# A change to a kernel

A Trainium2 kernel in raw Bass. Each change is traced through the code before it is run; then its result is given, and at the end why.

## The kernel

This version passes the check below. Parts that the changes do not touch are left out, as marked.

~~~python
import numpy as np
import concourse.bass as bass
# ... lines 3 to 8 stand in the diff
U32 = mybir.dt.uint32
ALU = mybir.AluOpType
ACT = mybir.ActivationFunctionType
AX = mybir.AxisListType.X
P = 128
BATCH, SEQ, D = 2, 1024, 256
TOK = BATCH * SEQ
KT = D // P
NT = TOK // P
BLK = 512
NB = TOK // BLK
TPB = BLK // P
E = 8
HEADS, DH = 16, 64
NCH = HEADS * DH // P
NQ = SEQ // P
HG = 4
NHG = HEADS // HG
UNITS = NQ * NHG
# ... lines 28 to 31 left out
LROW = P - 1 + SEQ
PAR = {}
_at = 0
for _n, _w in (("w0", 2), ("b0", 2), ("g0", 2), ("b1", 2), ("g1", 2), ("gn", 2), ("go", 2), ("qs", 1),
               ("ks", 1), ("nk", 1), ("nab", 16), ("nv", 1), ("b2", 1)):
# ... lines 37 to 41 left out
MOE = [dict(mt=1, sh=2, pair=True, top=2), dict(mt=4, sh=4, pair=True, top=1),
       dict(mt=8, sh=0, pair=False, top=2)]
NBLK = [TOK * m["top"] // SB + E - 1 for m in MOE[:2]]
ETILES = (3, 2)
assert sum(ETILES) * P == CAP
SLOTS = [NBLK[0] * SB, NBLK[1] * SB, E * CAP]
NTAB = max(NBLK) + 1
# ... lines 49 to 55 stand in the diff
    blocks = NBLK[l] if l < 2 else E * len(ETILES)
    return NB * MOE[l]["sh"] + blocks * MOE[l]["mt"]
def build(nc, A):
    ctx = ExitStack()
    with ctx:
        def sb(name, shape, dt=F32):
            return ctx.enter_context(nc.sbuf_tensor(name, shape, dt))
        def sem(name):
            return ctx.enter_context(nc.semaphore(name))
        xT = sb("xT", [P, KT, TOK])
        cst = sb("cst", [P, C_END])
        par = sb("par", [P, PAR_END])
        wbuf = [sb(f"wbuf{i}", [P, 4096]) for i in range(2)]
        wsh = sb("wsh", [P, 3072])
# ... lines 70 to 82 stand in the diff
        bits = sb("bits", [P, BITS // 2 * STEP], I32)
        put_i = sb("put_i", [P, 2 * NT], U32)
        get_i = sb("get_i", [P, 2 * NT], U32)
        btab = sb("btab", [P, NTAB], I32)
        ps = ctx.enter_context(nc.psum_tensor("ps", [P, 8 * BLK], F32))
        def bank(i, n=BLK):
            return ps[:, i * BLK:i * BLK + n]
# ... lines 90 to 113 left out
        cmpb = sb("cmpb", [P, P], BF16)
        cmpc = sb("cmpc", [P, (STEP - 1) * P], BF16)
        stdc, rstd = [sm(928, 4), sm(1136, 4)], [sm(932, 4), sm(1140, 4)]
        qs8, knull, kn1, kn2 = sm(936, 1), sm(937, 2), sm(939, 1), sm(940, 1)
# ... lines 118 to 126 left out
        vsel = sm(1216, 2 * HEADS)
        pnull = sb("pnull", [P, BATCH * NQ * HEADS])
        yT = TA[:, 0:KT * TOK].rearrange("p (k t) -> p k t", k=KT)
        aT = TA[:, KT * TOK:2 * KT * TOK].rearrange("p (k t) -> p k t", k=KT)
# ... lines 131 to 137 left out
        zrow = PB[:, 6912:6912 + D]
        ablk = [TA[:, 12288:16384].rearrange("p (c t) -> p c t", c=NCH),
                PB[:, 4096:8192].rearrange("p (c t) -> p c t", c=NCH)]
# ... lines 141 to 145 left out
        lnb = [lout, wsh[:, 0:1024].rearrange("p (k t) -> p k t", k=KT)]
# ... lines 147 to 149 left out
        lrow = PB[0:HEADS, 5664:5664 + LROW]
        qraw = [wbuf[0][:, c * BLK:(c + 1) * BLK] for c in range(8)] + [wbuf[1][:, c * BLK:(c + 1) * BLK] for c in (0, 5, 6, 7)]
        qsq = [wbuf[1][:, (1 + i) * BLK:(2 + i) * BLK] for i in range(2)]
        qout = [wbuf[1][:, (3 + i) * BLK:(4 + i) * BLK] for i in range(2)]
        wqk = PB[:, 4096:4096 + KT * 9 * P].rearrange("p (k m) -> p k m", k=KT)
        wv = PB[:, 6400:6400 + KT * DH].rearrange("p (k m) -> p k m", k=KT)
        bsel = PB[0:18, 6528:6528 + 9 * P]
# ... lines 157 to 162 stand in the diff
        pnT = wsh[:, 768:1024]
# ... lines 164 to 170 stand in the diff
                for l in range(3)]
        ys_d = [nc.dram_tensor(f"slots_out{l}", (SLOTS[l], D), F32, kind="Internal").ap() for l in range(3)]
        p_d = nc.dram_tensor("null_prob", (HEADS, TOK), F32, kind="Internal").ap()
        pr_d = nc.dram_tensor("null_share", (HEADS, TOK), F32, kind="Internal").ap()
        r_d = nc.dram_tensor("attn_rden", (HEADS, TOK), F32, kind="Internal").ap()
        const_in = sem("const_in")
        relw_in = sem("relw_in")
        wsh_in = sem("wsh_in")
        ln_src, ln_mean, ln_xc, ln_sq = sem("ln_src"), sem("ln_mean"), sem("ln_xc"), sem("ln_sq")
        ln_var, ln_std, ln_rstd, ln_bc, ln_out = (sem("ln_var"), sem("ln_std"), sem("ln_rstd"), sem("ln_bc"),
                                                  sem("ln_out"))
        silu_done, w1_done, w2_done, rows_done, rows_out = (sem("silu_done"), sem("w1_done"), sem("w2_done"),
                                                            sem("rows_done"), sem("rows_out"))
        logits_done, top_diff, top_exp = sem("logits_done"), sem("top_diff"), sem("top_exp")
        ge_ready, ge_count = sem("ge_ready"), sem("ge_count")
        tie_ready, tie_count = sem("tie_ready"), sem("tie_count")
        rank_ready, rank_count = sem("rank_ready"), sem("rank_count")
        score_done, rows_in, zeroed = sem("score_done"), sem("rows_in"), sem("zeroed")
        M = []
        for l in range(3):
# ... lines 191 to 195 left out
            M.append({n: sem(f"m{l}_{n}") for n in names})
        got_in = [sem(f"got_in{i}") for i in range(RING)]
        GOT = [16 * (NT // RING) * sum(m["top"] for m in MOE[:l]) for l in range(3)]
        dchain, cap_chain, att_chain = sem("dve_chain"), sem("cap_chain"), sem("att_chain")
        q_sqfree, q_tr, q_rnT = sem("q_sqfree"), sem("q_tr"), sem("q_rnT")
        pool_init = sem("pool_init")
        qkv_w_in, wout_in = sem("qkv_w_in"), sem("wout_in")
        q_mm, q_copied, q_sq, q_n2, q_std, q_rn, q_rb, q_norm = (
            sem("q_mm"), sem("q_copied"), sem("q_sq"), sem("q_n2"), sem("q_std"), sem("q_rn"), sem("q_rb"),
            sem("q_norm"))
        q_out = [sem("q_out0"), sem("q_out1")]
        v_mm, v_done, lrev_done = sem("v_mm"), sem("v_done"), sem("lrev_done")
        nk_sq, nk_mm, nk_std, nk_done = sem("nk_sq"), sem("nk_mm"), sem("nk_std"), sem("nk_done")
# ... lines 209 to 223 stand in the diff
        LN_REL, LN_QKV, LN_PROJ = 0, 4, 8
        def lane(i):
            return i % 2 if i < LN_QKV else 0
        class Blocks:
            def __init__(self, l):
                if l < 2:
                    self.nw = (4, 2)[l]
                    self.blocks = [dict(nt=SB // P, w=i, row=i * SB, fresh=True) for i in range(self.nw)]
                    self.turns, self.rest = divmod(NBLK[l], self.nw)
# ... lines 233 to 241 left out
        def wslot(l, w):
            return wbuf[w // 2][:, w % 2 * 2048:(w % 2 + 1) * 2048] if l == 0 else wbuf[w]
# ... lines 244 to 248 left out
        for qt in range(NQ):
            EV.append(_e)
            _e += NHG * 2 * len(groups(qt))
        EV_B = _e
        TR_B = 2 * EV_B
        def tr_index(u, h, g):
            qt, hg = divmod(u, NHG)
            n = len(groups(qt))
            return 2 * EV[qt] + (hg * HG + h) * n + g
        TB = (4, 5, 2, 3, 0, 1)
        def tr_bank(u, h, g):
            return TB[(h * len(groups(u // NHG)) + g) % len(TB)]
        def ev_engine(u, h, g):
            return (h * len(groups(u // NHG)) + g) % 2
        def ev_index(u, h, g):
            qt, hg = divmod(u, NHG)
            n = len(groups(qt))
            return EV[qt] + hg * 2 * n + (h * n + g) // 2
# ... lines 267 to 269 left out
        def _(sp):
            def zero_slots(l):
                n = SLOTS[l] // P
                sp.dma_start(xs_d[l][0:SLOTS[l], :].rearrange("(p n) d -> p n d", n=n),
                             zrow.unsqueeze(1).broadcast_to((P, n, D))).then_inc(zeroed, 16)
# ... lines 275 to 283 left out
            def shared_weights(l):
                sp.dma_start(wsh[:, 0:wcols(MOE[l]["sh"], True)], A[f"wsh{l}"]).then_inc(wsh_in, 16)
            def blocks(l):
                m, bl, src, mt, ss = M[l], BL[l], A[f"wexp{l}"], MOE[l]["mt"], NB * MOE[l]["sh"]
                ncol = wcols(mt, MOE[l]["pair"])
                def weights(it, k):
                    w = k % bl.n if l < 2 else bl.blocks[k]["w"]
                    if l < 2:
                        ex = sp.value_load(btab[0:1, bass.ds(it * bl.n + k, 1)], min_val=0, max_val=E - 1)
                    else:
                        ex = it * 2 + w
                    sp.dma_start(wslot(l, w)[:, 0:ncol], src[bass.ds(ex, 1)].rearrange("a p n -> (a p) n"))\
                      .then_inc(m[f"w{w}"], 16)
                def load(it, k):
                    b = bl.blocks[k]
                    sp.dma_start(rin[k % 2][:, 0:b["nt"], :],
                                 xs_d[l][bass.ds(it * bl.rows_turn + b["row"], b["nt"] * P), :]
# ... lines 301 to 323 left out
                if l < 2:
                    for k in range(2, bl.n):
                        step(first, k, k)
                    with sp.Fori(1, bl.turns) as it:
# ... lines 328 to 331 left out
                else:
# ... lines 333 to 335 left out
                    with sp.Fori(1, bl.turns) as it:
# ... lines 337 to 348 left out
                sp.dma_start(dst, src).then_inc(qkv_w_in, 16)
            sp.wait_ge(M[1]["acc"], NB)
            for h in range(HEADS):
                sp.dma_start(TA[:, h * SEQ:(h + 1) * SEQ],
                             bass.AP(l_d.tensor, h * LROW, [[1, P], [1, SEQ]])).then_inc(toep_in, 16)
            for b in range(NB):
# ... lines 355 to 370 stand in the diff
                for u in range(UNITS):
                    qt, hg = divmod(u, NHG)
                    if hg == 0 and 1 <= qt < NQ - 1:
                        sp.wait_ge(sim_done, (b * UNITS + qt * NHG) * HG)
                        load_q(qt + 1)
                    sp.wait_ge(o_copied, b * UNITS + u + 1)
                    sp.dma_start(o_d[:, hg * 2:hg * 2 + 2, bass.ds(b * SEQ + qt * P, P)], obuf[u % 2][:, :, :])\
                      .then_inc(o_out[u % 2], 16)
                    sp.dma_start(d_d[hg * HG:(hg + 1) * HG, bass.ds(b * SEQ + qt * P, P)],
                                 dbuf[u % 2][DH:DH + 1, :].rearrange("a (h q) -> a h q", h=HG))\
                      .then_inc(o_out[u % 2], 16)
                for i in range(2):
                    sp.wait_ge(o_out[i], (b + 1) * (UNITS * 16))
# ... lines 384 to 386 left out
            def load_scale(b):
                for par_ in range(2):
                    for j in range(2):
                        sp.dma_start(rden[j][par_ * 64:par_ * 64 + 64, :, :],
                                     bass.AP(r_d.tensor, (par_ + 8 * j) * TOK + b * BLK,
                                             [[0, 64], [2 * TOK, 4], [1, BLK]])).then_inc(scale_in, 16)
            sp.dma_start(dcmp, d_d.rearrange("h (a t) -> (h a) t", a=8)).then_inc(den_in, 16)
            sp.wait_ge(pn_cp, 1)
# ... lines 395 to 410 stand in the diff
                    load_ab(b)
                if b:
                    sp.wait_ge(ab_scaled, b)
                load_scale(b)
            sp.wait_ge(proj_mm, NB)
            blocks(2)
# ... lines 417 to 420 left out
        def _(pe):
            mm = nc.tensor.matmul
            def mean_pe(i, src):
                pe.wait_ge(ln_src, i + 1)
                for k in range(KT):
                    last = mm(bank(3 * lane(i)), meanm, src[:, k, :], start=(k == 0), stop=(k == KT - 1))
                last.then_inc(ln_mean, 1)
            def var_pe(i):
                pe.wait_ge(ln_sq, i + 1)
                for t in range(TPB):
                    for k in range(KT):
                        last = mm(bank(3 * lane(i) + 1)[:, t:t + 1], sq[lane(i)][:, k, t * P:(t + 1) * P], meanm[:, 0:1],
                                  start=(k == 0), stop=(k == KT - 1))
                last.then_inc(ln_var, 1)
            def spread_pe(i):
                pe.wait_ge(ln_rstd, i + 1)
                for t in range(TPB):
                    last = mm(bank(3 * lane(i) + 2)[:, t * P:(t + 1) * P],
                              rstd[lane(i)][:, t:t + 1].broadcast_to((P, P)), ident, start=True, stop=True)
                last.then_inc(ln_bc, 1)
            def relpos_pe(r):
                n = r // 4
                for b in range(2):
# ... lines 444 to 450 left out
                    elif n == 0:
                        pe.wait_ge(silu_done, b + 1)
                        for mt_ in range(KT):
                            for k in range(KT):
                                last = mm(bank(3 * b + 2 * mt_), w1sb[:, k * D + mt_ * P:k * D + (mt_ + 1) * P],
                                          louts[b][:, k, :], start=(k == 0), stop=(k == KT - 1))
                        last.then_inc(w1_done, 1)
                    else:
                        pe.wait_ge(silu_done, 2 + b + 1)
                        for k in range(KT):
                            last = mm(bank(3 * b + 1)[0:HEADS, :], w2sb[:, k * HEADS:(k + 1) * HEADS], louts[b][:, k, :],
# ... lines 462 to 467 left out
            def logits_pe(l, src):
                for t in range(NT):
                    o = bank(7)[:, t * E:(t + 1) * E]
                    for k in range(KT):
                        last = mm(o, src[:, k, t * P:(t + 1) * P], wrt[:, (l * KT + k) * E:(l * KT + k + 1) * E],
                                  start=(k == 0), stop=(k == KT - 1 and l > 0))
                    if l == 0:
                        b = t * P // SEQ
                        last = mm(o, cond[0:64, b:b + 1].broadcast_to((64, P)), wg[0:64, :], start=False, stop=True)
                last.then_inc(logits_done, 1)
            def ranks_pe(l, n):
                for i in range(2):
                    pe.wait_ge(rank_ready, n * 2 + i + 1)
                    mm(bank(7)[:, 0:P], ones_bf[:, :] if i == 0 else tri_bf[:, :], cmpb[:, :], start=True, stop=True)\
# ... lines 482 to 522 left out
            def blocks_pe(l):
# ... lines 524 to 563 left out
                base = NB * MOE[l]["sh"]
# ... lines 565 to 590 left out
            mm(bank(5)[:, 0:1], b64, kn1, start=True, stop=True).then_inc(nk_mm, 1)
# ... lines 592 to 603 left out
            def n2_mm(b, c):
                pe.wait_ge(q_sq, b * 9 + c + 1)
                for t in range(TPB):
                    o = bank(5)[:, (t * 9 + c) * 2:(t * 9 + c) * 2 + 2]
                    last = mm(o, qsq[c % 2][:, t * P:(t + 1) * P], sel2, start=True, stop=True)
                last.then_inc(q_n2 if c == 8 else q_sqfree, 1)
            def spread_norm(b, c):
# ... lines 611 to 615 left out
                mm(bank(6 + n % 2), bsel[:, c * P:(c + 1) * P], rnT, start=True, stop=True).then_inc(q_rb, 1)
# ... lines 617 to 621 left out
            for b in range(NB):
                pe.wait_ge(ln_out, LN_QKV + b + 1)
                nxt = LN_QKV + b + 1
                for c in range(9):
# ... lines 626 to 631 left out
                    for k in range(KT):
                        last = mm(bank(3 + n % 2), wqk[:, k, c * P:(c + 1) * P], (lrev if c == 8 else lnb[b % 2])[:, k, :],
# ... lines 634 to 654 left out
                for t in range(TPB):
                    for k in range(KT):
                        last = mm(bank(1)[:, t * DH:(t + 1) * DH], lrev[:, k, t * P:(t + 1) * P], wv[:, k, :],
# ... lines 658 to 663 left out
            pe.wait_ge(nk_done, 2)
            with pe.Fori(0, BATCH) as b:
                ub = b * UNITS
                def left(u, banks):
                    last = {}
                    for h in range(HG):
                        for g in range(len(groups(u // NHG))):
                            if tr_bank(u, h, g) in banks:
                                last[ev_engine(u, h, g)] = ev_index(u, h, g) + 1
                    for e in sorted(last):
                        pe.wait_ge(evac[e], b * EV_B + last[e])
# ... lines 675 to 684 stand in the diff
                        if u * HG + h >= 2:
# ... lines 686 to 697 stand in the diff
                for u in range(UNITS):
                    qt, hg = divmod(u, NHG)
                    n = 0
                    done = []
                    for h in range(HG):
                        pe.wait_ge(exp_done, (ub + u) * HG + h + 1)
                        for g, (k0, k1) in enumerate(groups(qt)):
# ... lines 705 to 707 left out
                            if n == 2:
                                pe.wait_ge(added, (ub + u + 1) * HG)
# ... lines 710 to 715 left out
                    if u + 1 < UNITS:
                        sims(u + 1)
                    for e in range(2):
                        pe.wait_ge(evac[e], b * EV_B + EV[qt] + (hg + 1) * 2 * len(groups(qt)))
                    if u >= 1:
                        pe.wait_ge(o_copied, ub + u)
                    for kt in range(qt + 1):
                        last = mm(bank(6)[0:DH + 1, :], vcur[:, (NQ - 1 - qt + kt) * (DH + 1):(NQ - qt + kt) * (DH + 1)],
                           probT[:, kt, :, :].rearrange("p h q -> p (h q)"), start=(kt == 0), stop=(kt == qt))
                    last.then_inc(av_done, 1)
            pe.wait_ge(pn_done, BATCH * UNITS)
            for b in range(BATCH):
                last = nc.tensor.transpose(bank(0)[:, b * P:(b + 1) * P], pnull[:, b * P:(b + 1) * P], ident)
            last.then_inc(pn_tr, 1)
            pe.wait_ge(wout_in, 16)
            for c in range(NCH):
                last = mm(bank(1)[0:HEADS, 0:D], vsel[:, HEADS - 2 - 2 * c:2 * HEADS - 2 - 2 * c], wout[:, c, :],
                          start=(c == 0), stop=(c == NCH - 1))
# ... lines 734 to 740 stand in the diff
                for k in range(KT):
                    o = bank(3 + 2 * (b % 2) + k)
                    mm(o, wnull[:, k * P:(k + 1) * P], prT[:, b * BLK:(b + 1) * BLK], start=True, stop=False)
                    for c in range(NCH):
                        last = mm(o, wout[:, c, k * P:(k + 1) * P], ablk[b % 2][:, c, :],
                                  start=False, stop=(c == NCH - 1))
# ... lines 747 to 757 left out
            with pe.Fori(0, BITS // 2) as i:
                pe.wait_ge(ge_ready, i + 1)
                mm(bank(7)[:, 0:(STEP - 1) * P], ones_bf[:, :], cmpc[:, :], start=True, stop=True).then_inc(ge_count, 1)
            for i in range(3):
                pe.wait_ge(tie_ready, i + 1)
                mm(bank(7)[:, 0:P], ones_bf[:, :] if i < 2 else tri_bf[:, :], cmpb[:, :], start=True, stop=True)\
# ... lines 764 to 768 left out
        def _(act):
# ... lines 770 to 779 left out
            def rows_act(l):
# ... lines 781 to 783 left out
                for t in range(NT):
                    act.wait_ge(m["rowt"], t // 2 + 1)
                    src = ps[:, (4 + t // 2 % 2) * BLK + (t % 2) * D:(4 + t // 2 % 2) * BLK + (t % 2) * D + D]
# ... lines 787 to 791 left out
            def moe_act(l):
# ... lines 793 to 808 left out
                with act.Fori(0, bl.turns) as it:
# ... lines 810 to 861 left out
            with act.Fori(0, BATCH) as b:
                ub = b * UNITS
                def exps(u):
                    qt, hg = divmod(u, NHG)
                    for h in range(HG):
                        act.wait_ge(added, (ub + u) * HG + h + 1)
                        fn(prob[h][:, 0:(qt + 1) * P], prob[h][:, 0:(qt + 1) * P], ACT.Exp,
                           bias=negm[:, (u % 2) * 4 + h:(u % 2) * 4 + h + 1]).then_inc(exp_done, 1)
                    act.wait_ge(dn_done, ub + u + 1)
                    fn(pnull[:, bass.ds(b * (NQ * HEADS) + (qt * HEADS + hg * HG), HG)], dn, ACT.Exp).then_inc(pn_done, 1)
                exps(0)
                for u in range(UNITS):
                    qt, hg = divmod(u, NHG)
                    for h in range(HG):
# ... lines 876 to 881 left out
                    if u + 1 < UNITS:
                        exps(u + 1)
            act.wait_ge(pn_tr, 1)
            fn(pnT, bank(0)[:, 0:BATCH * P], ACT.Copy).then_inc(pn_cp, 1)
            act.wait_ge(wn_mm, 1)
            fn(wnull, bank(1)[0:HEADS, 0:D], ACT.Copy).then_inc(wn_cp, 1)
# ... lines 888 to 897 left out
        def _(pool):
# ... lines 899 to 902 left out
            def put_rows(l):
# ... lines 904 to 908 left out
                for t in range(NT):
                    if l:
                        pool.wait_ge(m["rows"], t + 1)
                    for c in range(MOE[l]["top"]):
                        nc.gpsimd.indirect_dma_start(
                            out=xs_d[l][:, :], out_offset=bass.IndirectOffsetOnAxis(ap=put_i[:, c * NT + t:c * NT + t + 1], axis=0),
                            in_=rows[:, t, :], in_offset=None).then_inc(m["put"], 16)
            def store_blocks(l):
                m, bl = M[l], BL[l]
                pool.sem_inc(m["yfree"], 2)
                def store(it, k):
                    b = bl.blocks[k]
                    pool.wait_ge(m["yrow"], it * bl.n + k + 1)
                    nc.gpsimd.dma_start(ys_d[l][bass.ds(it * bl.rows_turn + b["row"], b["nt"] * P), :]
# ... lines 923 to 926 left out
                with pool.Fori(0, bl.turns) as it:
# ... lines 928 to 931 left out
            def get_rows(l):
                m = M[l]
                for t in range(NT):
                    if t >= RING:
                        pool.wait_ge(m["mixt"], t - RING + 1)
                    for c in range(MOE[l]["top"]):
                        nc.gpsimd.indirect_dma_start(
                            out=got[t % RING][c], out_offset=None, in_=ys_d[l][:, :],
                            in_offset=bass.IndirectOffsetOnAxis(ap=get_i[:, c * NT + t:c * NT + t + 1], axis=0))\
                            .then_inc(got_in[t % RING], 16)
            for l in range(2):
                put_rows(l)
                store_blocks(l)
                get_rows(l)
            for b in range(NB):
                pool.wait_ge(ln_out, LN_QKV + b + 1)
# ... lines 948 to 953 stand in the diff
        @block.vector
        def _(dve):
            v = nc.vector
            chain = [0]
            def link(ins):
                chain[0] += 1
                ins.then_inc(dchain, 1)
                dve.wait_ge(dchain, chain[0])
            def center_dve(i, src):
# ... lines 963 to 965 left out
                v.tensor_tensor(xc[lane(i)], src, bank(3 * lane(i)).unsqueeze(1).broadcast_to((P, KT, BLK)), ALU.subtract)\
# ... lines 967 to 981 left out
            def relpos_dve(r):
                n = r // 4
                for b in range(2):
                    i = LN_REL + 2 * n + b
                    if r < 0:
                        for k in range(KT):
                            last = v.tensor_scalar(lsrcs[b][:, k, :], posr[:, b * BLK:(b + 1) * BLK], pr("w0", k), pr("b0", k),
                                                   ALU.mult, ALU.add)
# ... lines 990 to 996 left out
                    elif n == 0:
                        dve.wait_ge(w1_done, b + 1)
                        for k in range(KT):
                            last = v.tensor_scalar(lsrcs[b][:, k, :], bank(3 * b + 2 * k), pr("b1", k), None, ALU.add)
                        last.then_inc(ln_src, 1)
                    else:
                        dve.wait_ge(w2_done, b + 1)
                        v.tensor_scalar(lrow[:, P - 1 + b * BLK:P - 1 + (b + 1) * BLK], bank(3 * b + 1)[0:HEADS, :],
                                        par[0:HEADS, PAR["b2"][0]:PAR["b2"][1]], None, ALU.add).then_inc(rows_done, 1)
# ... lines 1006 to 1008 left out
            def bt(x):
                return x.unsqueeze(2).broadcast_to((P, NT, E))
            def be(x):
                return x.unsqueeze(1).broadcast_to((P, NT, E))
# ... lines 1013 to 1018 left out
            def second(first, tmp):
                link(v.scalar_tensor_tensor(out=tmp, in0=first, scalar=NEG, in1=L, op0=ALU.mult, op1=ALU.add))
            def route(l):
# ... lines 1022 to 1028 left out
                if l == 0:
                    v.tensor_tensor(Zc, M2, M1, ALU.subtract).then_inc(top_diff, 1)
# ... lines 1031 to 1041 left out
                else:
                    v.tensor_tensor(t3(R4), L3, bt(M1), ALU.subtract).then_inc(top_diff, 1)
# ... lines 1044 to 1098 left out
            def slots(l):
                if l == 1:
                    v.tensor_copy(cmpb[:, :], R1).then_inc(rank_ready, 1)
                elif l == 0:
                    v.tensor_tensor(cmpb[:, :], R1, R2, ALU.add).then_inc(rank_ready, 1)
# ... lines 1104 to 1143 left out
            def shared_dve(l, acc):
                m, sh = M[l], MOE[l]["sh"]
                def add(n):
# ... lines 1147 to 1151 left out
                    else:
                        v.tensor_tensor(a, a, y, ALU.add).then_inc(m["yacc"], 1)
# ... lines 1154 to 1172 left out
            def blocks_dve(l):
                m, bl, mt, pair = M[l], BL[l], MOE[l]["mt"], MOE[l]["pair"]
                def turn(it, n0, s0, nblk):
# ... lines 1176 to 1182 left out
                    def give_out(k):
# ... lines 1184 to 1186 left out
                        if bl.blocks[k]["nt"] == 3:
                            v.tensor_copy(yrow[o][:, 2, :], bank(2, D))
                        v.tensor_copy(yrow[o][:, 0:2, :], ps[:, 4 * BLK:6 * BLK]
                                      .rearrange("p (t d) -> p t d", t=2)[:, :, 0:D]).then_inc(m["yrow"], 1)
# ... lines 1191 to 1202 left out
                base = NB * MOE[l]["sh"]
                with dve.Fori(0, bl.turns) as it:
                    turn(it, it * bl.n, it * (bl.n * mt) + base, bl.n)
                if bl.rest:
                    turn(bl.turns, bl.turns * bl.n, bl.turns * bl.n * mt + base, bl.rest)
            def mix_dve(l, acc):
                m, top = M[l], MOE[l]["top"]
                def add(b):
                    dve.wait_ge(m["mixt"], (b + 1) * TPB)
                    a = acc[:, :, b * BLK:(b + 1) * BLK]
                    v.tensor_tensor(a, a, ps[:, mix_bank(l, b) * BLK:(mix_bank(l, b) + 2) * BLK]
                                    .rearrange("p (k t) -> p k t", k=KT), ALU.add).then_inc(m["acc"], 1)
                for t in range(NT):
# ... lines 1216 to 1219 left out
                    else:
                        link(v.tensor_scalar(g[0], g[0], wts[:, t:t + 1], None, ALU.mult))
                        v.scalar_tensor_tensor(out=g[0], in0=g[1], scalar=wts[:, NT + t:NT + t + 1], in1=g[0],
                                               op0=ALU.mult, op1=ALU.add).then_inc(m["mixed"], 1)
                    if t % TPB == (1 if l else 0) and t >= TPB:
                        add(t // TPB - 1)
                    if l == 0 and t and t % 2 == 0:
                        relpos_dve(t // 2 - 1)
                add(NB - 1)
# ... lines 1229 to 1239 left out
            v.tensor_tensor(kn1, pr("nk"), pr("nk"), ALU.mult).then_inc(nk_sq, 1)
# ... lines 1241 to 1245 left out
            link(v.tensor_tensor(kn2, kn2, pr("nk"), ALU.mult))
            link(v.tensor_tensor(kn2, kn2, pr("ks"), ALU.mult))
            v.tensor_scalar(knull, sel2, kn2, None, ALU.mult).then_inc(nk_done, 1)
            link(v.memset(vsel, 0.0))
            v.tensor_scalar(vsel[:, HEADS - 2:HEADS], sel2, pr("nv"), None, ALU.mult).then_inc(nk_done, 1)
# ... lines 1251 to 1255 left out
                dve.sem_inc(ln_src, 1)
            ln_dve(LN_QKV, xT[:, :, 0:BLK], lnb[0], "gn")
            def normalise(b, c):
                n = b * 9 + c
                dve.wait_ge(q_rb, n + 1)
                if c < NCH:
# ... lines 1262 to 1268 stand in the diff
                                       in1=bank(6 + n % 2), op0=ALU.mult, op1=ALU.mult).then_inc(q_norm, 1)
            for b in range(NB):
                nxt = LN_QKV + b + 1
                for c in range(9):
                    if b:
                        normalise(b - 1, c)
# ... lines 1275 to 1287 left out
                for t in range(TPB):
                    tt = (b ^ 1) * TPB + t
                    o = vall[:, tt * (DH + 1):(tt + 1) * (DH + 1)]
                    v.tensor_scalar(o[:, 0:DH], bank(1)[:, t * DH:(t + 1) * DH], maskf[:, tt:tt + 1], None, ALU.mult)
                    last = v.tensor_copy(o[:, DH:DH + 1], maskf[:, tt:tt + 1])
# ... lines 1293 to 1297 left out
            with dve.Fori(0, BATCH) as b:
                ub = b * UNITS
                at_c = [0]
                def tick(ins):
                    at_c[0] += 1
                    ins.then_inc(att_chain, 1)
                def adds(u):
                    qt, hg = divmod(u, NHG)
                    nk = (qt + 1) * P
                    o4 = (u % 2) * 4
                    sn = sn2[:, o4:o4 + 4]
                    dve.wait_ge(null_mm, ub + u + 1)
                    dve.wait_ge(sim_done, (ub + u) * HG + 1)
                    tick(v.tensor_tensor(sn, bank(7)[:, 0:HG], pr("nab")[:, hg * HG:(hg + 1) * HG], ALU.add))
                    for h in range(HG):
                        off = (hg * HG + h) * SEQ
                        tick(v.tensor_tensor_reduce(out=prob[h][:, 0:nk], in0=ps[:, (h % 2) * 2 * BLK:(h % 2) * 2 * BLK + nk],
                                                    in1=TA[:, off:off + nk], scale=1.0, scalar=-3.0e38,
                                                    op0=ALU.add, op1=ALU.max, accum_out=mx[:, o4 + h:o4 + h + 1]))
                        dve.wait_ge(att_chain, b * ATT_LINKS + at_c[0])
                        if h + 1 < HG:
                            dve.wait_ge(sim_done, (ub + u) * HG + h + 2)
                        v.tensor_scalar(negm[:, o4 + h:o4 + h + 1], mx[:, o4 + h:o4 + h + 1], sn[:, h:h + 1], -1.0,
                                        ALU.max, ALU.mult).then_inc(added, 1)
                    dve.wait_ge(added, (ub + u + 1) * HG)
# ... lines 1323 to 1329 stand in the diff
                    qt, hg = divmod(u, NHG)
                    for h in range(HG):
                        for g, (k0, k1) in enumerate(groups(qt)):
                            if ev_engine(u, h, g) != 1:
                                continue
                            dve.wait_ge(tr_done, b * TR_B + tr_index(u, h, g) + 1)
                            v.tensor_copy(probT[:, k0:k1, h, :], bank(tr_bank(u, h, g))[:, 0:(k1 - k0) * P]
                                          .rearrange("p (k q) -> p k q", q=P)).then_inc(evac[1], 1)
                    if u + 1 < UNITS:
                        adds(u + 1)
                    dve.wait_ge(av_done, ub + u + 1)
                    if u >= 2:
                        dve.wait_ge(o_out[u % 2], b * (UNITS * 16) + (u // 2) * 32)
# ... lines 1343 to 1345 left out
                    for a in range(2):
                        v.tensor_copy(obuf[u % 2][a * 64:a * 64 + 64, :, :], src[0:DH, :, a, :])
                    v.tensor_copy(dbuf[u % 2][DH:DH + 1, :], bank(6)[DH:DH + 1, :]).then_inc(o_copied, 1)
                assert at_c[0] == ATT_LINKS
            dve.wait_ge(den_in, 32)
            link(v.tensor_tensor(dcmp, dcmp, pcmp, ALU.add))
            link(v.reciprocal(rcmp, dcmp))
            v.tensor_tensor(pcmp, pcmp, rcmp, ALU.mult).then_inc(rden_done, 1)
# ... lines 1354 to 1371 left out
_OUT = ("out_dram", (P, KT, TOK))
def kernel(**inp):
# ... lines 1374 to 1383 left out
    def expert(gate, up, down):
        parts = [flat(feat(gate))] + ([flat(feat(up))] if up is not None else [])
        parts.append(flat(down.reshape(-1, P, D).transpose(1, 0, 2)))
# ... lines 1387 to 1389 left out
    def rep(a):
        return _np.broadcast_to(a.reshape(1, -1), (P, a.size))
# ... lines 1392 to 1394 left out
    arr["xT"] = c(feat(g["x"].reshape(TOK, D).T))
    cst = _np.zeros((P, C_END), _np.float32)
    cst[:, C_ID:C_ID + P] = _np.eye(P)
    cst[:, C_MEAN:C_MEAN + P] = 1.0 / D
# ... lines 1399 to 1413 left out
    pieces = dict(w0=col(g["L1_cond_w0"][0]), b0=col(g["L1_cond_b0"]), g0=col(g["L1_cond_g0"]),
                  b1=col(g["L1_cond_b1"]), g1=col(g["L1_cond_g1"]), gn=col(g["L1_cond_g_norm"]),
                  go=col(g["L1_cond_g_out"]), qs=dup(g["L1_cond_q_scale"]), ks=dup(g["L1_cond_k_scale"]),
                  nk=dup(cond[0]), nab=rep(g["L1_cond_null_attn_bias"]), nv=dup(cond[1]), b2=b2)
# ... lines 1418 to 1451 left out
~~~

## The check

Each version is built for the chip and then run in the instruction-level simulator with its race detector on. The run must end, and the outputs must be finite and agree with the reference within bounds. A version can fail by a data race, a semaphore race, a deadlock, NaN or inf, wrong values, a read of memory that it has not written, or a refusal by the build. The simulator fills memory that was never written with NaN and refuses most reads of bytes that still belong to an earlier tile.

## Change 1, to the kernel above

~~~diff
--- before.py
+++ after.py
@@ -3,6 +3,7 @@
 from concourse import mybir
 from contextlib import ExitStack
 F32 = mybir.dt.float32
+F32R = mybir.dt.float32r
 BF16 = mybir.dt.bfloat16
 I32 = mybir.dt.int32
 U8 = mybir.dt.uint8
@@ -49,7 +50,7 @@
 C_ID, C_MEAN, C_B64, C_TRI, C_SEL, C_WD, C_EPS = 0, 128, 256, 384, 512, 514, 522
 C_JT, C_KT, C_EB, C_TR = 523, 531, 531 + NTAB, 539 + NTAB
 C_END = C_TR + 2 * NT
-ATT_LINKS = UNITS * (HG + 1)
+ATT_LINKS = UNITS * (HG + 1) + 1
 def wcols(mt, pair):
     return (2 if pair else 1) * KT * mt * P + mt * D
 def steps_of(l):
@@ -70,13 +71,11 @@
         small = sb("small", [P, 2048])
         TA = sb("TA", [P, HEADS * SEQ])
         PB = sb("PB", [P, 8192])
-        kall = sb("kall", [P, TOK])
         vall = sb("vall", [P, NT * (DH + 1)])
-        kcur = sb("kcur", [P, SEQ])
+        kcur = [sb(f"kcur{i}", [P, SEQ], F32R) for i in range(2)]
         vcur = sb("vcur", [P, NQ * (DH + 1)])
-        qtile = [sb(f"qtile{i}", [P, NCH, P]) for i in range(2)]
+        qtile = [sb(f"qtile{i}", [P, HEADS, P], F32R) for i in range(2)]
         obuf = [sb(f"obuf{i}", [P, 2, P]) for i in range(2)]
-        dbuf = [sb(f"dbuf{i}", [DH + 1, HG * P]) for i in range(2)]
         ones_bf = sb("ones_bf", [P, P], BF16)
         tri_bf = sb("tri_bf", [P, P], BF16)
         mask8 = sb("mask8", [P, NT], U8)
@@ -157,6 +156,9 @@
         rnT = PB[0:18, 7680:7680 + BLK]
         prob = [PB[:, h * SEQ:(h + 1) * SEQ] for h in range(HG)]
         probT = PB[:, 4096:8192].rearrange("p (k h q) -> p k h q", k=NQ, h=HG)
+        qraw2 = [wbuf[1][:, i * 2048:(i + 1) * 2048].rearrange("p (h q) -> p h q", h=HEADS) for i in range(2)]
+        dbuf = [wsh[0:DH + 1, i * BLK:(i + 1) * BLK] for i in range(2)]
+        kall = wsh[:, 1024:3072]
         wout = wbuf[0][:, 0:NCH * D].rearrange("p (c m) -> p c m", c=NCH)
         rden = [wbuf[1][:, 0:2048].rearrange("p (c t) -> p c t", c=4), wbuf[1][:, 2048:4096].rearrange("p (c t) -> p c t", c=4)]
         dcmp, rcmp, pcmp = wsh[:, 0:256], wsh[:, 256:512], wsh[:, 512:768]
@@ -164,7 +166,7 @@
         wnull = wsh[0:HEADS, 1024:1024 + D]
         prT = TA[0:HEADS, 0:TOK]
         l_d = nc.dram_tensor("bias_rows", (HEADS, LROW), F32, kind="Internal").ap()
-        q_d = nc.dram_tensor("q_tiles", (P, NCH, TOK), F32, kind="Internal").ap()
+        q_d = nc.dram_tensor("q_tiles", (DH, HEADS, TOK), F32, kind="Internal").ap()
         o_d = nc.dram_tensor("attn_num", (P, NCH, TOK), F32, kind="Internal").ap()
         d_d = nc.dram_tensor("attn_den", (HEADS, TOK), F32, kind="Internal").ap()
         xs_d = [nc.dram_tensor(f"slots_in{l}", (SLOTS[l] + (2 * TOK if l == 2 else 0), D), F32, kind="Internal").ap()
@@ -209,15 +211,15 @@
         toep_in = sem("toep_in")
         kv_cur = sem("kv_cur")
         q_in = [sem("q_in0"), sem("q_in1")]
+        q_round, q_split = sem("q_round"), sem("q_split")
         null_mm, sim_done, added, dn_done = (sem("null_mm"), sem("sim_done"),
                                                         sem("added"), sem("dn_done"))
         exp_done, pn_done, tr_done = sem("exp_done"), sem("pn_done"), sem("tr_done")
         evac = [sem("evac_act"), sem("evac_dve")]
         av_done, o_copied = sem("av_done"), sem("o_copied")
         o_out, batch_stored = [sem("o_out0"), sem("o_out1")], sem("batch_stored")
-        pn_tr, pn_cp, pn_out, wn_mm, wn_cp, pr_in = (sem("pn_tr"), sem("pn_cp"), sem("pn_out"), sem("wn_mm"), sem("wn_cp"),
-                                                 sem("pr_in"))
-        den_in, rden_done, rden_out = sem("den_in"), sem("rden_done"), sem("rden_out")
+        pn_tr, pn_cp, den_out, wn_mm, wn_cp = sem("pn_tr"), sem("pn_cp"), sem("den_out"), sem("wn_mm"), sem("wn_cp")
+        den_in, rden_done = sem("den_in"), sem("rden_done")
         ab_in, scale_in = [sem("ab_in0"), sem("ab_in1")], sem("scale_in")
         ab_scaled, proj_mm, proj_cp = sem("ab_scaled"), sem("proj_mm"), sem("proj_cp")
         y_out = sem("y_out")
@@ -355,16 +357,19 @@
                 for c in range(NCH):
                     n = b * 9 + c
                     sp.wait_ge(q_norm, n + 1)
-                    sp.dma_start(q_d[:, c, b * BLK:(b + 1) * BLK], qout[c % 2]).then_inc(q_out[c % 2], 16)
+                    for a in range(2):
+                        sp.dma_start(q_d[:, 2 * c + a, b * BLK:(b + 1) * BLK], qout[c % 2][a * DH:(a + 1) * DH, :])\
+                          .then_inc(q_out[c % 2], 16)
             for i in range(2):
-                sp.wait_ge(q_out[i], 16 * NB * NCH // 2)
+                sp.wait_ge(q_out[i], 16 * NB * NCH)
             sp.wait_ge(q_norm, NB * 9)
             sp.dma_start(wout, A["wout"]).then_inc(wout_in, 16)
             sp.sem_inc(batch_stored, 1)
             with sp.Fori(0, BATCH) as b:
                 def load_q(qt):
-                    sp.dma_start(qtile[qt % 2][:, :, :], q_d[:, :, bass.ds(b * SEQ + qt * P, P)])\
-                      .then_inc(q_in[qt % 2], 16)
+                    for a in range(2):
+                        sp.dma_start(qraw2[qt % 2][a * DH:(a + 1) * DH, :, :], q_d[:, :, bass.ds(b * SEQ + qt * P, P)])\
+                          .then_inc(q_in[qt % 2], 16)
                 sp.wait_ge(kv_cur, b + 1)
                 load_q(0)
                 load_q(1)
@@ -395,16 +400,16 @@
             for b in range(BATCH):
                 for qt in range(NQ):
                     sp.dma_start(p_d[:, b * SEQ + qt * P:b * SEQ + (qt + 1) * P],
-                                 pnT[qt * HEADS:(qt + 1) * HEADS, b * P:(b + 1) * P]).then_inc(pn_out, 16)
-            sp.wait_ge(pn_out, 16 * BATCH * NQ)
+                                 pnT[qt * HEADS:(qt + 1) * HEADS, b * P:(b + 1) * P]).then_inc(den_out, 16)
+            sp.wait_ge(den_out, 16 * BATCH * NQ)
             sp.dma_start(pcmp, p_d.rearrange("h (a t) -> (h a) t", a=8)).then_inc(den_in, 16)
             load_ab(0)
             load_ab(1)
             sp.wait_ge(rden_done, 1)
-            sp.dma_start(r_d.rearrange("h (a t) -> (h a) t", a=8), rcmp).then_inc(rden_out, 16)
-            sp.dma_start(pr_d.rearrange("h (a t) -> (h a) t", a=8), pcmp).then_inc(rden_out, 16)
-            sp.wait_ge(rden_out, 32)
-            sp.dma_start(prT, pr_d).then_inc(pr_in, 16)
+            sp.dma_start(r_d.rearrange("h (a t) -> (h a) t", a=8), rcmp).then_inc(den_out, 16)
+            sp.dma_start(pr_d.rearrange("h (a t) -> (h a) t", a=8), pcmp).then_inc(den_out, 16)
+            sp.wait_ge(den_out, 16 * (BATCH * NQ + 2))
+            sp.dma_start(prT, pr_d).then_inc(den_in, 16)
             for b in range(NB):
                 if b >= 2:
                     sp.wait_ge(proj_mm, b - 1)
@@ -675,10 +680,9 @@
                 def sims(u):
                     qt, hg = divmod(u, NHG)
                     nk = (qt + 1) * P
-                    if hg == 0:
-                        pe.wait_ge(q_in[qt % 2], (b * (NQ // 2) + qt // 2 + 1) * 16)
-                    for c in range(2):
-                        last = mm(bank(7)[:, 2 * c:2 * c + 2], qtile[qt % 2][:, hg * 2 + c, :], knull,
+                    pe.wait_ge(q_split, ub + u + 1)
+                    for h in range(HG):
+                        last = mm(bank(7)[:, h:h + 1], qraw2[qt % 2][0:DH, hg * HG + h, :], knull[0:DH, 0:1],
                                   start=True, stop=True)
                     last.then_inc(null_mm, 1)
                     for h in range(HG):
@@ -686,12 +690,12 @@
                             pe.wait_ge(added, (ub + u) * HG + h - 1)
                         if h < 2 and u:
                             left(u - 1, (2 * h, 2 * h + 1))
-                        base = (h % 2) * 64
                         for f in range(0, nk, BLK):
                             w = min(BLK, nk - f)
-                            last = mm(ps[:, (h % 2) * 2 * BLK + f:(h % 2) * 2 * BLK + f + w],
-                                      qtile[qt % 2][base:base + 64, hg * 2 + h // 2, :], kcur[base:base + 64, SEQ - nk + f:SEQ - nk + f + w],
-                                      start=True, stop=True)
+                            for i in range(2):
+                                last = mm(ps[:, (h % 2) * 2 * BLK + f:(h % 2) * 2 * BLK + f + w],
+                                          qtile[qt % 2][:, hg * HG + h, :], kcur[i][:, SEQ - nk + f:SEQ - nk + f + w],
+                                          start=(i == 0), stop=(i == 1))
                         last.then_inc(sim_done, 1)
                 pe.wait_ge(kv_cur, b + 1)
                 sims(0)
@@ -734,7 +738,7 @@
             last.then_inc(wn_mm, 1)
             pe.wait_ge(pn_cp, 1)
             pe.wait_ge(wn_cp, 1)
-            pe.wait_ge(pr_in, 16)
+            pe.wait_ge(den_in, 48)
             for b in range(NB):
                 pe.wait_ge(ab_scaled, b + 1)
                 prev = LN_PROJ + b - 1
@@ -948,6 +952,21 @@
                 if b:
                     pool.wait_ge(v_mm, b)
                 nc.gpsimd.tensor_copy(lrev, lnb[b % 2][:, :, ::-1]).then_inc(lrev_done, 1)
+            with pool.Fori(0, BATCH) as b:
+                pool.wait_ge(kv_cur, b + 1)
+                for u in range(UNITS):
+                    qt, hg = divmod(u, NHG)
+                    heads = slice(hg * HG, (hg + 1) * HG)
+                    if hg == 0:
+                        pool.wait_ge(q_in[qt % 2], (b * (NQ // 2) + qt // 2 + 1) * 32)
+                        if qt >= 2:
+                            pool.wait_ge(sim_done, (b * UNITS + (qt - 1) * NHG) * HG)
+                    raw = qraw2[qt % 2][:, heads, :]
+                    nc.gpsimd.tensor_tensor(qtile[qt % 2][:, heads, :], raw, raw, ALU.max).then_inc(q_round, 1)
+                    pool.wait_ge(q_round, b * UNITS + u + 1)
+                    lo = qtile[qt % 2][DH:P, heads, :]
+                    nc.gpsimd.tensor_tensor(lo, qraw2[qt % 2][DH:P, heads, :], lo.bitcast(F32), ALU.subtract)\
+                        .then_inc(q_split, 1)
             put_rows(2)
             store_blocks(2)
             get_rows(2)
@@ -1262,7 +1281,7 @@
                     dst = qout[c % 2]
                     w = b * (NCH // 2) + c // 2
                     if w:
-                        dve.wait_ge(q_out[c % 2], 16 * w)
+                        dve.wait_ge(q_out[c % 2], 32 * w)
                 else:
                     dst = kall[:, (b ^ 1) * BLK:((b ^ 1) + 1) * BLK]
                 v.scalar_tensor_tensor(out=dst, in0=qraw[n % len(qraw)], scalar=(qs8 if c < NCH else pr("ks")),
@@ -1323,7 +1342,10 @@
                     if u:
                         dve.wait_ge(pn_done, ub + u)
                     v.tensor_tensor(dn, sn, negm[:, o4:o4 + 4], ALU.add).then_inc(dn_done, 1)
-                v.tensor_copy(kcur[:, :], kall[:, bass.ds(b * SEQ, SEQ)])
+                keys = kall[:, bass.ds(b * SEQ, SEQ)]
+                tick(v.tensor_copy(kcur[0][:, :], keys))
+                dve.wait_ge(att_chain, b * ATT_LINKS + 1)
+                v.tensor_tensor(kcur[1][:, :], keys, kcur[0][:, :].bitcast(F32), ALU.subtract)
                 v.tensor_copy(vcur[:, :], vall[:, bass.ds(b * (NQ * (DH + 1)), NQ * (DH + 1))]).then_inc(kv_cur, 1)
                 adds(0)
                 for u in range(UNITS):
~~~

### Trace

1. The hunks, in the diff's order.
 - `F32R` is added.
 - `ATT_LINKS` becomes 32*5+1 = 161.
 - Buffers: `kall` and `dbuf` lose their own storage; `kcur` becomes two F32R tiles; `qtile` becomes [128,16,128] F32R, two of them.
 - Views: `qraw2` on `wbuf[1]`, `dbuf` on `wsh[0:65, 0:1024]`, `kall` on `wsh[:, 1024:3072]`.
 - `q_d` becomes (64,16,TOK).
 - Semaphores: `q_round` and `q_split` are new; `pn_out` and `rden_out` merge into `den_out`; `pr_in` merges into `den_in`.
 - SP: two q stores per chunk, two loads per `load_q`, and renamed waits.
 - PE: `sims` waits on `q_split`, takes null logits from `qraw2`, and runs two accumulating matmuls per column block. The projection waits `den_in` 48.
 - Pool: a new loop rounds q and forms its remainder.
 - DVE: `q_out` wait 32*w; `kcur` is split in two.

2. Space per partition. Removed: `kall` 8192 B and `dbuf` 2*2048 B, 12288 B in all. Added: `kcur` 8192-4096 = 4096 B and `qtile` 2*(8192-4096) = 8192 B, 12288 B in all. Net 0. Semaphores: three out, three in (`q_round`, `q_split`, `den_out`).

3. Does the q layout keep the heads? Formerly head hg*4+h lay in chunk hg*2+h//2 at half h%2. The store writes `q_d[:, 2 * c + a, ...]` from `qout[c % 2][a * DH:(a + 1) * DH, :]`, so head = 2c+a, the same. Each chunk now gives 32. Per lane 4 blocks * 4 chunks * 32 = 512 = `16 * NB * NCH`. The DVE wait `32 * w` is w complete chunks. Both close.

4. `load_q` puts the same 64 rows in both halves of `qraw2`, 32 counts each time. Pool waits `(b * (NQ // 2) + qt // 2 + 1) * 32`: qt=0 32, qt=2 64, qt=7 128 on lane 1, b=1 qt=0 160. Four loads per lane and batch give 128, so the counts agree. Can two loads of one lane be in flight together? `load_q(qt + 1)` waits for all sims of qt-1, and those required `q_split`, hence the earlier load. No.

5. Is `wbuf[1]` free when `qraw2` is first loaded? SP has waited both `q_out` totals and `sp.wait_ge(q_norm, NB * 9)`, which follows the reads of `qraw`, `qsq` and `qout`. The later writer `load_scale` stands after SP's `o_out` waits, which follow all sims and therefore all Pool reads. Free.

6. Pool's two instructions: the first writes `qtile` on all partitions and increments `q_round`; `pool.wait_ge(q_round, b * UNITS + u + 1)` stands before the second, which rereads and rewrites partitions 64..127. The Trainium skill warns that Q7 cores are not ordered by program order; the wait covers that. Both operands are SBUF, with no PSUM. Overwriting `qtile[qt % 2]` at qt=2 waits `sim_done` for all of qt=0; at b=1 `kv_cur` 2 comes after DVE's wait for batch 0's last `av_done`, which PE issues after all sims. Closed.

7. PE: `q_split` reaches 32 per batch, and `ub + u + 1` matches. The null logit uses `knull[0:DH, 0:1]`; `sel2` column 0 serves the first half of partitions and the raw copy is in 0..63. One bank receives start/stop pairs i=0 then i=1 for the same columns, closing each block before the next. The sum is (q_hi+q_lo)·(k_hi+k_lo), with keys on both halves as the old `base` slices used them.

8. DVE: `tick(...)` makes `at_c` 1 and the wait is `b * 161 + 1`. Thirty-two units add 5 links each, so the assertion at 161 holds. `kcur[1]` and `vcur` precede the `kv_cur` increment on the same engine. Cycle check: sims(0) needs Pool, which needs `kv_cur` 1 and the loads, which also need only `kv_cur` 1. No cycle.

9. Merged counters: `den_in` goes 16 (dcmp), 32 (pcmp), and 48 only after `rden_done`, which itself needs 32. `den_out` 256 is fully waited before the two further stores; 16*18 = 288. Both are unambiguous.

10. `kall` on `wsh[:, 1024:3072]`: `lnb[1]` ends at 1024. `wnull` at 1024:1280 is written after `wn_mm`, long after DVE's batch 1 copy that released `kv_cur` to PE. Other users of these columns in lines 131 to 149 are left out; nothing printed collides.

11. `dbuf` on `wsh[0:65, 0:1024]`: `dbuf[1]` is columns 512:1024, and DVE writes row 64. Overlaps with later users: `dcmp` 0:256, `rcmp` 256:512, `pcmp` 512:768 and `pnT = wsh[:, 768:1024]`. `dcmp` and `pcmp` are loaded by SP after its `o_out` waits, and `rcmp` follows `den_in`. What orders `pnT`?

12. `pnT` is written by ACT: `act.wait_ge(pn_tr, 1)`, then `fn(pnT, bank(0)[:, 0:BATCH * P], ACT.Copy)`. This writes all 128 partitions, row 64 included. `pn_tr` comes from PE's transposes, behind `pe.wait_ge(pn_done, BATCH * UNITS)`. `pn_done` 64 comes from `exps(31)` of batch 1, which ACT issues inside the body of unit 30.

13. Last trip, b=1, u=31. PE waits `o_copied` for `ub + u` = 63, meaning units through 30 of this batch are copied. It issues the final value matmuls with `av_done`, then the transposes and `pn_tr`. DVE, on `av_done` 64, copies two halves to `obuf[1]` and then does `v.tensor_copy(dbuf[u % 2][DH:DH + 1, :], bank(6)[DH:DH + 1, :])`, row 64 of columns 512:1024. SP then reads that row into `d_d`.

14. Does any wait put the ACT copy after that? PE does not wait `o_copied` 64 before the transposes; the printed lines from `last.then_inc(av_done, 1)` to `last.then_inc(pn_tr, 1)` are adjacent. On ACT, `exps(u + 1)` is directly followed by the `pn_tr` wait. The omitted ACT lines 876 to 881 are inside the unit body, before this. They could hold evacuations, which precede the value matmuls by `evac`, and so cannot wait on unit 31's `o_copied` without stopping PE. In the reverse direction, DVE waits only `av_done` and `o_out`, neither following ACT's copy. So row 64, columns 768:1024, has an ACT write unordered with a DVE write, and also with the following DMA read. With separate `dbuf` storage these were different bytes.

15. Ranking: the `pnT`/`dbuf[1]` overlap is unordered on every schedule, since no chain of semaphores joins the accesses. Wrong denominators or null shares would follow as a consequence. Everything else traced closes, apart from the unseen aliases. The forecast is a data race in `wsh` at the end of the attention loop.

Verdict before the run: it fails with a data race (chance of passing: 5 in 100).

### Result

The version was refused by the build.

~~~text
AssertionError: tensor_tensor on nc.gpsimd: max with in0 dt.float32, in1 dt.float32 and out dt.float32r has no Pool-engine datapath: with a floating-point out the Pool engine runs only pow, or add, subtract and mult on floating-point inputs (neuron-cc: NCC_IBIR766 "the Pool engine only supports pow/add/subtract/mult for float TensorTensor", or NCC_IXCG966 / NCC_IXCG083 when in0 is a 32- or 64-bit integer); use nc.vector.tensor_tensor
  line 1470, in kernel: build(nc, A)
  line 901, in build: @block.gpsimd
  line 965, in _: nc.gpsimd.tensor_tensor(qtile[qt % 2][:, heads, :], raw, raw, ALU.max).then_inc(q_round, 1)
~~~

## Trying a fix

The build refuses Pool's first q instruction: `tensor_tensor` with `ALU.max`, `in0` and `in1` float32, `out` float32r. For a `tensor_tensor` with a floating-point output, Pool runs only pow, or add, subtract and mult on floating-point inputs. Change 1 added `raw, raw, ALU.max` to round q into `qtile`; step 6 checked ordering and operands' memory, not the operation. The following `ALU.subtract` is allowed. A repair must return `raw` unchanged before rounding, through an allowed operation. Multiplying by the constant `ones_bf`, broadcast over four heads, does that and keeps the work on Pool. Separately, steps 11 to 14 found `pnT` overlapping `dbuf[1]` at row 64, columns 768:1024. ACT must also wait until unit 63's DMA has read that row; `o_out[1]` then stands at 2*32*16 = 1024.

~~~diff
--- before.py
+++ after.py
@@ -887,4 +887,5 @@
                         exps(u + 1)
             act.wait_ge(pn_tr, 1)
+            act.wait_ge(o_out[1], BATCH * UNITS * 16)
             fn(pnT, bank(0)[:, 0:BATCH * P], ACT.Copy).then_inc(pn_cp, 1)
             act.wait_ge(wn_mm, 1)
@@ -963,5 +964,6 @@
                             pool.wait_ge(sim_done, (b * UNITS + (qt - 1) * NHG) * HG)
                     raw = qraw2[qt % 2][:, heads, :]
-                    nc.gpsimd.tensor_tensor(qtile[qt % 2][:, heads, :], raw, raw, ALU.max).then_inc(q_round, 1)
+                    one = ones_bf[:, :].unsqueeze(1).broadcast_to((P, HG, P))
+                    nc.gpsimd.tensor_tensor(qtile[qt % 2][:, heads, :], raw, one, ALU.mult).then_inc(q_round, 1)
                     pool.wait_ge(q_round, b * UNITS + u + 1)
                     lo = qtile[qt % 2][DH:P, heads, :]
~~~

Mult is an operation the message permits, and a factor of one leaves only the output's rounding. The new ACT wait follows every `dbuf[1]` read; SP and DVE need nothing further from ACT to reach 1024, so no cycle arises. Risks are the mixed float32 and bfloat16 inputs, the left-out initialisation of `ones_bf`, which likely holds ones since its matmuls count, and unseen aliases in `wsh`. These leave a pass more likely than not. Chance of passing: 72 in 100.

The patched version failed with a data race.

~~~text
RaceCondition: Serialization hazard (Pool instruction with Q7 core 0 reading SBUF partitions 64-79 then Pool instruction with Q7 core 4 reading SBUF partitions 64-79): the earlier instruction is Pool instruction #148 and engine Pool is only synchronized with Pool instructions through #147 when the current instruction issues; two Q7 cores both reading, or both writing, the same 16 SBUF partitions at the same time can corrupt data and hang the Pool engine (seen on trn2 hardware). Make the Pool engine wait for the earlier instruction's completion before it issues the current one.
Earlier instruction:
I-7850 :  PL TensorTensor wait:S[q_round]>=R[Pool_tmp_7847] out=[dt.float32r@qtile0_set+131072:[[2048, 64], [1, 512]]] in=[dt.float32@wbuf1_set+262144:[[4096, 64], [1, 512]], dt.float32@qtile0_set+131072:[[2048, 64], [1, 512]]] op=AluOpType.subtract  update:S[q_split]++1
Current instruction:
[cut]
~~~

### A second try, on top of the first

The first fault is gone: the build accepts mult and the run reaches a Pool hazard that the refusal hid. The message, cut before the current instruction is named, gives as the earlier one the subtract with `update:S[q_split]++1`. Its operands start at `DH`, partition 64, so core 0 reads partitions 64-79. The next unit's mult likely is the current one: it starts at partition 0, so core 4 reads 64-79. Pool waits on `q_round` between mult and subtract, but on nothing between the subtract and the next mult. Other columns do not help, since the hazard goes by partitions. Change 1's second instruction set it off. Pool must wait for each subtract's `q_split`, which is `b * UNITS + u + 1`, before going on. Placed after the subtract, the wait also covers the loop's back edge and later Pool work.

~~~diff
--- before.py
+++ after.py
@@ -970,4 +970,5 @@
                     nc.gpsimd.tensor_tensor(lo, qraw2[qt % 2][DH:P, heads, :], lo.bitcast(F32), ALU.subtract)\
                         .then_inc(q_split, 1)
+                    pool.wait_ge(q_split, b * UNITS + u + 1)
             put_rows(2)
             store_blocks(2)
~~~

Each unit now runs mult, wait, subtract, wait, so no two Pool instructions with different start partitions overlap. The count is 32 per batch and 64 in all, the same one that PE waits for, and only Pool's own subtract raises it, so no cycle arises. The race stopped the run before its end, so the ACT wait, the `wsh` aliases and the values of the split products may still be untested. A pass is likely. Chance of passing: 80 in 100.

The patched version passed the check.

The pass confirms that the build accepts mult by `ones_bf`, that `q_split` clears the Pool hazard, and that values agree; it was not run on a chip. The patch cures both reported faults. No run tested the `o_out[1]` wait alone; it gives up the overlap of ACT's copy with the last stores, where moving `pnT` into `kall`'s dead columns, clear of `wnull`, would not by the printed lines. "but on nothing between the subtract and the next mult" is false: at `hg == 0` Pool waits `q_in` and, from `qt` 2, `sim_done`, though neither covers the preceding subtract, and `kv_cur` between batches does. That `ones_bf` holds ones rests on left-out lines.

## Why change 1 failed

The rule that decides the refusal comes from the message: it admits a few operations for a `tensor_tensor` on the Pool engine with a floating-point output, and `max` is not among them. The assertion is raised while `build` is still emitting instructions. Before change 1 the printed Pool lines had no `tensor_tensor`; PE read q straight from the loaded tile.

The second fault has its own rule. In a Pool compute instruction the Q7 cores are counted from the start partition of the operand, so two instructions with different starts can give the same 16 partitions to different cores. Program order does not keep those cores apart, and disjoint columns do not help; where both instructions read, or both write, those partitions, the earlier instruction's completion has to be waited for, or an explicit drain must stand between them. The wait on `q_round` supplied that inside a unit, and nothing supplied it from one unit's subtract to the next unit's first instruction within a batch.

On a chip. The build refuses this version, so no program exists and nothing reaches a chip.

The trace in hindsight. Step 6 went wrong twice. It cleared the Pool pair with "Both operands are SBUF, with no PSUM", having checked memory and ordering but never the operation. The printed `ALU.max` with float inputs and an F32R output on `nc.gpsimd` was the thing to question. It also applied the skill's warning about Q7 cores to one pair only, the two instructions of a unit. Between a unit's subtract and the next unit's first instruction, within a batch, the failing version has no `q_split` wait, and the first try's run shows that the check needs one.

Steps 11 to 14 found an overlap that stands in the printed code: `pnT` at columns 768:1024 and `dbuf[1]` at 512:1024 share row 64, with no printed wait between the ACT write and the DVE write. The patched version orders them by ACT's wait on `o_out[1]`. A refusal comes before any run, so this race could not be first; whether the simulator would report it was not tested, since the wait was there in both runs. Step 15 ranked it without a finished legality check, and its "Everything else traced closes" was false for the Pool `max` and for the order between units.

To carry over. When a change adds a `tensor_tensor` on the Pool engine, check its ALU operation against the input and output dtypes before tracing order: by the message, a floating-point output allows only pow, or add, subtract and mult on floating-point inputs. A refusal by the build ranks ahead of any race found in the same change. Then compare the start partitions of each Pool compute instruction's operands with those of every earlier one whose completion Pool has not yet waited for, across loop turns too: where the starts of two operands that are both read, or both written, differ and their partitions overlap, a wait for the earlier one's completion or an explicit drain must stand between them.
